# A change to a kernel

A Trainium2 kernel in raw Bass. Each change is traced through the code before it is run; then its result is given, and at the end why.

## The inputs

From the reference program:

~~~python
kernel_name = 'mk_gps_d1_gnn_r8_8fad8c'
~~~

The reference program's inputs, by name, type and shape:

~~~text
x: float32 [6250, 256]
src: int32 [200000]
dst: int32 [200000]
L0_gnn_W0: float32 [256, 256]
L0_gnn_att_src0: float32 [4, 64]
L0_gnn_att_dst0: float32 [4, 64]
L0_gnn_bias0: float32 [256]
L0_gnn_ln_g0: float32 [256]
L0_gnn_ln_b0: float32 [256]
L0_gnn_W1: float32 [256, 256]
L0_gnn_att_src1: float32 [4, 64]
L0_gnn_att_dst1: float32 [4, 64]
L0_gnn_bias1: float32 [256]
L0_gnn_ln_g1: float32 [256]
L0_gnn_ln_b1: float32 [256]
L0_gnn_W2: float32 [256, 256]
L0_gnn_att_src2: float32 [1, 256]
L0_gnn_att_dst2: float32 [1, 256]
L0_gnn_bias2: float32 [256]
L0_gnn_ln_g2: float32 [256]
L0_gnn_ln_b2: float32 [256]
L0_mix_Wqkv: float32 [768, 256]
L0_mix_ln1_g: float32 [256]
L0_mix_ln1_b: float32 [256]
L0_mix_W1: float32 [256, 256]
L0_mix_b1: float32 [256]
L0_mix_W2: float32 [256, 256]
L0_mix_b2: float32 [256]
L0_mix_ln2_g: float32 [256]
L0_mix_ln2_b: float32 [256]
L0_ffn_gamma: float32 [256]
L0_ffn_beta: float32 [256]
L0_ffn_Wr: float32 [256, 8]
L0_ffn_br: float32 [8]
L0_ffn_W1: float32 [8, 256, 512]
L0_ffn_b1: float32 [8, 512]
L0_ffn_W2: float32 [8, 512, 256]
L0_ffn_b2: float32 [8, 256]
~~~

## The kernel

This version passes the check below. Parts that the changes do not touch are left out, as marked.

~~~python
from contextlib import ExitStack
from itertools import zip_longest
import concourse.bass as bass
from concourse import mybir
F32 = mybir.dt.float32
BF16 = mybir.dt.bfloat16
I32 = mybir.dt.int32
ALU = mybir.AluOpType
ACT = mybir.ActivationFunctionType
AX = mybir.AxisListType
P = 128
N = 6250
# ... lines 13 to 17 left out
H = 4
D = C // H
RW = C + H
GE = 2 * P
GW = RW + H
TG = -(-E // GE)
WG = 10
WS = 2 * WG
NW = -(-(TG + NB - 1) // WG)
NG = NW * WG
# ... lines 28 to 33 left out
RING = 4
# ... lines 35 to 38 left out
    def add(self, ins):
        ins.then_inc(self.sem, 1)
        self.n += 1
# ... lines 42 to 49 left out
class Phase:
# ... lines 51 to 62 left out
    def ps(self, name, shape, dt=F32):
        return self.ctx.enter_context(self.nc.psum_tensor(f"{self.name}_{name}", shape, dt))
# ... lines 65 to 69 left out
def prepare_walk(nc, src, dst, st, dr):
    pad_rows = TG + 1
    with Phase(nc, "walk") as ph:
# ... lines 73 to 88 left out
        wordF = ph.sb("wordF", [P, NW, WG])
        wordS = ph.sb("wordS", [P, NW])
        pow2 = ph.sb("pow2", [P, WG])
# ... lines 92 to 102 left out
        before = ph.sb("before", [1, 2], BF16)
        ps_row = ph.ps("ps_row", [P, 2, 512])
        ps_col = ph.ps("ps_col", [P, 512])
        ps_tr = ph.ps("ps_tr", [P, 4, 512])
# ... lines 107 to 217 left out
        def _(v):
            ch = Chain(v, dve)
            v.memset(ones[:, :], 1.0).then_inc(iotas, 1)
            for n in range(1, WG):
# ... lines 222 to 243 left out
            rb = row_blk[:, 0:NG].rearrange("p (w g) -> p w g", g=WG)
            ch.add(v.tensor_copy(wordF[:, :, 0:1], rb[:, :, 0:1]))
            ch.link(v.tensor_tensor(wordF[:, :, 1:WG], rb[:, :, 1:WG], rb[:, :, 0:WG - 1], ALU.subtract))
            ch.link(v.tensor_tensor(wordF[:, :, 1:WG], wordF[:, :, 1:WG],
                                    pow2[:, 1:WG].unsqueeze(1).broadcast_to([P, NW, WG - 1]), ALU.mult))
# ... lines 249 to 325 left out
def over_ring(eng, step, peeled=1):
# ... lines 327 to 342 left out
def node_phase(nc, layer, st, io, dr):
    first, final = layer == 0, layer == 3
    acc, AD, own, terms = st["acc"], st["AD"], st["own"], st["terms"]
    with Phase(nc, f"node{layer}") as ph:
        X = ph.sb("X", [P, TILE_RING, C])
# ... lines 348 to 370 left out
        psA = [ph.ps(f"psA{k}", [P, 512]) for k in range(2)]
        psB = [ph.ps(f"psB{k}", [P, 512]) for k in range(2)]
        psW = ph.ps("psW", [P, 512])
        psS = ph.ps("psS", [P, 512])
# ... lines 375 to 467 left out
        def _(v):
# ... lines 469 to 482 left out
            if not first:
                sums = acc[:, :, 0:RW].rearrange("p b (h f) -> p b h f", h=H)[:, :, :, D]
                c0.add(v.tensor_tensor(tu[:, :, :], own[:, :, :], AD[:, :, :], ALU.add))
                c0.link(v.tensor_scalar(zr[:, :, :], sums, 0.5, 1.0, ALU.is_ge, ALU.subtract))
                c0.add(v.scalar_tensor_tensor(out=lr[:, :, :], in0=tu[:, :, :], scalar=SLOPE, in1=tu[:, :, :],
                                              op0=ALU.mult, op1=ALU.max))
                c0.link(v.scalar_tensor_tensor(out=most[:, :, :], in0=zr[:, :, :], scalar=BIG, in1=acc[:, :, RW:GW],
# ... lines 490 to 494 left out
                c0.link(v.tensor_tensor(zr[:, :, :], sums, es[:, 1, :, :], ALU.mult))
# ... lines 496 to 593 left out
                a.wait_ge(stats_ready, b + 1)
                a.activation(sd[:, slot, :], mv[:, slot, 1:2], ACT.Sqrt, bias=eps[:, :]).then_inc(sd_ready, 1)
            std(0, 0)
            def step(i, slot, last):
                b = TILE_RING * i + slot
                if not last:
                    std((slot + 1) % TILE_RING, b + 1)
                if final:
                    return
                a.wait_ge(turned, b + 3)
                a.wait_ge(projected, b + 1)
                a.activation(hT[:, slot, :, :].rearrange("p a b -> p (a b)"), psA[slot % 2][:, 0:C], ACT.Copy).then_inc(hT_ready, 1)
                if slot or not is_zero(i):
                    extend(i - (slot == 0), (slot - 1) % TILE_RING)
            def extend(i, slot):
                b = TILE_RING * i + slot
                a.wait_ge(projected, b + 3)
                if not is_zero(i):
                    a.wait_ge(ext_out[slot], 16 * i)
                scores = by_head(psB[slot % 2][:, 0:RW])[:, :, D]
                a.activation(AD[:, bass.ds(b, 1), :].rearrange("p a h -> p (a h)"), psB[slot % 2][:, RW:RW + H], ACT.Copy)
                a.activation(own[:, bass.ds(b, 1), :].rearrange("p a h -> p (a h)"), scores, ACT.Copy)
                a.activation(ext[:, slot, :], psB[slot % 2][:, 0:RW], ACT.Copy).then_inc(ext_ready, 1)
            over_ring(a, step, peeled=2)
            if not final:
                extend(NB // TILE_RING, 0)
        @block.tensor
        def _(pe):
            if final:
                return
            pe.sem_inc(turned, 2)
            pe.sem_inc(projected, 2)
            pe.wait_ge(weights_in, 16 * (1 + n_att))
            for k in range(2):
                for o in range(2):
                    mm = pe.transpose(psW[:, (o * 2 + k) * P:(o * 2 + k + 1) * P], W[:, k, o * P:(o + 1) * P], st["ident"][:, :])
            mm.then_inc(w_turned, 1)
            pe.wait_ge(wT_ready, 1)
            for k in range(2):
                for o in range(2):
                    mm = pe.matmul(psS[:, k * 2 * H:(k + 1) * 2 * H], WT[:, o, k * P:(k + 1) * P], att[:, o, :],
                                   start=(o == 0), stop=(o == 1))
            mm.then_inc(w_scored, 1)
            pe.wait_ge(wx_ready, 6)
            def step(i, slot, last):
                b = TILE_RING * i + slot
                pe.wait_ge(h_ready, b + 2)
                pe.wait_ge(hT_ready, b + 1)
                for k in range(2):
                    mm = pe.transpose(psA[slot % 2][:, k * P:(k + 1) * P], Hn[:, slot, k * P:(k + 1) * P], st["ident"][:, :])
                mm.then_inc(turned, 1)
                if slot or not is_zero(i):
                    project(b - 1, slot - 1)
            def project(b, slot):
                pe.wait_ge(hT_ready, b + 3)
                pe.wait_ge(ext_ready, b + 1)
                for k in range(2):
                    mm = pe.matmul(psB[slot % 2][:, 0:RW + H], hT[:, slot % TILE_RING, k, :], Wx[:, k, :], start=(k == 0), stop=(k == 1))
                mm.then_inc(projected, 1)
            over_ring(pe, step, peeled=2)
            project(NB - 1, 0)
def wait_past(eng, sem, count):
    if not isinstance(count, int) or count > 0:
        eng.wait_ge(sem, count)
# ... lines 658 to 665 stand in the diff
        G = [ph.sb(f"G{r}", [P, WS, GW]) for r in range(RING)]
        index = [ph.sb(f"index{r}", [P, WS], I32) for r in range(RING)]
        node = [ph.sb(f"node{r}", [P, WG, KEPT], BF16) for r in range(RING)]
        masks = ph.sb("masks", [P, RING, 1 + 3 * P], BF16)
        links = ph.sb("links", [P, RING, 2, WS], BF16)
        rels = ph.sb("rels", [P, WS * P], BF16)
        OHT = ph.sb("OHT", [P, WS, P], BF16)
        OH = ph.sb("OH", [P, WS, P])
        front = [ph.sb(f"front{r}", [P, P]) for r in range(RING)]
        alpha = [ph.sb(f"alpha{r}", [P, H, LANES]) for r in range(RING)]
        ad = ph.sb("ad", [P, H, WS])
        tu = ph.sb("tu", [P, H, WS])
        diff = ph.sb("diff", [P, H, WS])
        run = ph.sb("run", [P, P])
        seg = ph.sb("seg", [P, P])
        half = ph.sb("half", [P, P])
        greatest = ph.sb("greatest", [P, P])
        starts = ph.sb("starts", [P, LANES])
        ends = ph.sb("ends", [P, LANES])
        onto = ph.sb("onto", [P, 1 + WS])
        back = ph.sb("back", [P, LANES])
        left = ph.sb("left", [P, LANES])
        right = ph.sb("right", [P, LANES])
        leftT = ph.sb("leftT", [P, LANES])
        rightT = ph.sb("rightT", [P, LANES])
# ... lines 691 to 701 stand in the diff
        cleared = ph.sem("cleared")
        index_ready = ph.sem("index_ready")
        gathered = [ph.sem(f"gathered{r}") for r in range(RING)]
        masks_in = [ph.sem(f"masks_in{r}") for r in range(RING)]
        rels_in = ph.sem("rels_in")
        node_ready = ph.sem("node_ready")
        front_ready = ph.sem("front_ready")
        oht_ready = ph.sem("oht_ready")
        oh_ready = ph.sem("oh_ready")
        ad_spread = ph.sem("ad_spread")
        ad_ready = ph.sem("ad_ready")
        tu_ready = ph.sem("tu_ready")
        alpha_ready = ph.sem("alpha_ready")
        turned = ph.sem("turned")
        ran = ph.sem("ran")
        seg_ready = ph.sem("seg_ready")
        edges_turned = ph.sem("edges_turned")
        scanned = ph.sem("scanned")
        reach_ready = ph.sem("reach_ready")
        carried = ph.sem("carried")
        reach_turned = ph.sem("reach_turned")
        half_ready = ph.sem("half_ready")
        greatest_ready = ph.sem("greatest_ready")
        drop_ready = ph.sem("drop_ready")
        dropped_ready = ph.sem("dropped_ready")
        turned_back = ph.sem("turned_back")
        diff_ready = ph.sem("diff_ready")
        topped = ph.sem("topped")
        weights_ready = ph.sem("weights_ready")
        fade_spread = ph.sem("fade_spread")
        fade_ready = ph.sem("fade_ready")
        faded = ph.sem("faded")
        weighed = ph.sem("weighed")
        summed = ph.sem("summed")
        added = ph.sem("added")
        passed_pool = ph.sem("passed_pool")
        passed_sp = ph.sem("passed_sp")
# ... lines 739 to 746 stand in the diff
            rounds = (NW - ahead) // RING
            for w in range(-early, RING):
                step(w // RING, w % RING)
            with eng.Fori(1, rounds) as i:
                for n in range(RING):
                    step(i, n)
            for w in range(RING * rounds, NW):
                step(w // RING, w % RING)
        def later(i, n, k):
            return i + (n + k) // RING, (n + k) % RING
        def exists(i, n, k=0):
            return not isinstance(i, int) or 0 <= RING * i + n + k < NW
        def blocks_of(eng, w):
            word = eng.value_load(words[0:1, bass.ds(w, 1)], min_val=0, max_val=64 * 2 ** (WG - 1) - 1)
            b = eng.snap(word & 63)
            for g in range(WG):
                b = nc.s_assert_within(b, 0, NB - 1, skip_runtime_bounds_check_because=ROWS_SEEN)
                yield b
                if g < WG - 1:
                    b = eng.snap(b + ((word >> (6 + g)) & 1))
        @block.sync
        def _(sp):
            def load_masks(i, n):
                w = RING * i + n
                if not isinstance(w, int) or w >= RING:
                    wait_apart(sp, greatest_ready, w - RING + 1, passed_sp)
                for h in range(H):
                    sp.dma_start(masks[LANES * h:LANES * h + WS, n, 1:1 + 3 * P], dr["lanes"][bass.ds(w * WS, WS), :]
                                 ).then_inc(masks_in[n], 16)
                for h in range(H):
                    for k, row in ((0, LANES * h), (1, LANES * h + LANES - 1)):
                        sp.dma_start(links[row:row + 1, n, :, :], dr["links"][k:k + 1, :, bass.ds(w * WS, WS)]
                                     ).then_inc(masks_in[n], 16)
            def load_rels(i, n):
                w = RING * i + n
                if not isinstance(w, int) or w > 0:
                    wait_apart(sp, front_ready, w, passed_sp)
                    wait_apart(sp, oht_ready, 2 * w, passed_sp)
                sp.dma_start(rels[:, :], dr["rel"][bass.ds(w * WG, WG), :].rearrange("(a g) e -> a (g e)", a=1)
                             .broadcast_to([P, WS * P])).then_inc(rels_in, 16)
            load_rels(0, 0)
            sp.wait_ge(cleared, 2)
            for n in range(RING):
                load_masks(0, n)
            def step(i, n):
                if exists(i, n) and exists(i, n, RING):
                    load_masks(i + 1, n)
                if exists(i, n, RING):
                    load_rels(i + 1, n)
            over_windows(sp, step, RING, 3)
        @block.gpsimd
        def _(g):
            def step(i, n):
                w = RING * i + n
                g.wait_ge(index_ready, w + 1)
                for k in range(CHUNKS):
                    if not isinstance(i, int) or i > 0:
                        wait_apart(g, summed, WG * (w - RING) + 2 * k + 2, passed_pool)
                    for s in range(4 * k, 4 * k + 4):
                        g.indirect_dma_start(G[n][:, s, 0:RW], None, dr["rows"],
                                             bass.IndirectOffsetOnAxis(index[n][:, s:s + 1], 0)).then_inc(gathered[n], 16)
            over_windows(g, step, 0, 0)
        @block.scalar
        def _(a):
            def make_index(i, n):
                w = RING * i + n
                wait_past(a, gathered[n], 16 * WS * i)
                a.activation(index[n][:, :], srcT[:, bass.ds(w * WG, WG), :].rearrange("p g j -> p (g j)"), ACT.Copy
                             ).then_inc(index_ready, 1)
            def load_node(i, n):
                w = RING * i + n
                wait_past(a, ad_spread, w - RING + 1)
                for g, b in enumerate(blocks_of(a, w)):
                    ins = a.activation(node[n][:, g, :], terms[:, bass.ds(b, 1), :, :].rearrange("p a h k -> p (a h k)"), ACT.Copy)
                ins.then_inc(node_ready, 1)
            def exponentials(i, n):
                w = RING * i + n
                a.wait_ge(diff_ready, w + 1)
                wait_past(a, weighed, CHUNKS * w)
                a.activation(ps_w.rearrange("p s h -> p h s"), diff[:, :, :], ACT.Exp).then_inc(weights_ready, 1)
                a.activation(scores(n), diff[:, :, :], ACT.Exp).then_inc(weights_ready, 1)
            def fades(i, n):
                w = RING * i + n
                a.wait_ge(fade_spread, w + 1)
                if exists(i, n, 1):
                    a.wait_ge(turned, w + 2)
                wait_past(a, faded, w)
                a.activation(fade[:, :], ps_fade, ACT.Exp).then_inc(fade_ready, 1)
            for n in range(RING):
                make_index(0, n)
# ... lines 837 to 849 stand in the diff
                w = RING * i + n
# ... lines 851 to 856 stand in the diff
            def turn(i, n):
                w = RING * i + n
                pe.wait_ge(alpha_ready, w + 1)
                wait_past(pe, ran, w)
                wait_past(pe, fade_ready, w - 1)
                pe.transpose(ps_turn, alpha[n][:, :, :].rearrange("p h s -> p (h s)"), ident[:, :]).then_inc(turned, 1)
            def turn_back(i, n):
                w = RING * i + n
                pe.wait_ge(greatest_ready, w + 1)
                wait_past(pe, diff_ready, w)
                wait_past(pe, topped, w)
                pe.transpose(ps_back, greatest[:, :], ident[:, :]).then_inc(turned_back, 1)
            def spread_fade(i, n):
                w = RING * i + n
                pe.wait_ge(front_ready, w + 1)
# ... lines 872 to 877 stand in the diff
                for g in groups:
                    if g == 0:
                        pe.wait_ge(topped, w + 1)
# ... lines 881 to 910 stand in the diff
            v.memset(links[:, :, :, :], 0.0).then_inc(cleared, 1)
            for n in range(RING):
                v.memset(alpha[n][:, :, :], 0.0).then_inc(cleared, 1)
            v.memset(onto[:, 0:1], -BIG).then_inc(cleared, 1)
            v.memset(back[:, :], -BIG).then_inc(cleared, 1)
            v.memset(left[:, :], 0.0).then_inc(cleared, 1)
            v.memset(right[:, :], 0.0).then_inc(cleared, 1)
            v.tensor_copy(ps_iota, iota[:, :]).then_inc(cleared, 1)
            v.wait_ge(cleared, 2 + RING + 5)
            def turn_onehots(i, n):
                w = RING * i + n
                v.wait_ge(rels_in, 16 * w + 16)
                wait_past(v, fade_spread, w - RING + 1)
                v.tensor_scalar(front[n][:, :], ps_iota, rels[:, 0:1], None, ALU.is_equal).then_inc(front_ready, 1)
                wait_past(v, ad_spread, w)
                for c in range(2):
                    s = slice(c * WG, (c + 1) * WG)
                    v.tensor_scalar(OHT[:, s, :].rearrange("p s e -> p (s e)"), rels[:, c * WG * P:(c + 1) * WG * P], lane[:, 0:1],
                                    None, ALU.is_equal).then_inc(oht_ready, 1)
            def sum_ad(i, n):
                w = RING * i + n
                v.wait_ge(ad_spread, w + 1)
                v.tensor_reduce(ad[:, :, :], ps_ad[:, 0:WS * KEPT].rearrange("p (s h k) -> p h s k", h=H, k=3), AX.X, ALU.add
                                ).then_inc(ad_ready, 1)
            def sum_scores(i, n):
                w = RING * i + n
                v.wait_ge(ad_ready, w + 1)
                v.wait_ge(gathered[n], 16 * WS * i + 16 * WS)
                v.tensor_tensor(tu[:, :, :], ad[:, :, :], scores(n), ALU.add).then_inc(tu_ready, 1)
            def leak(i, n):
                w = RING * i + n
                v.wait_ge(tu_ready, w + 1)
                v.scalar_tensor_tensor(out=alpha[n][:, :, 0:WS], in0=tu[:, :, :], scalar=SLOPE, in1=tu[:, :, :],
                                       op0=ALU.mult, op1=ALU.max).then_inc(alpha_ready, 1)
            def scan_on(i, n):
                w = RING * i + n
                v.wait_ge(turned, w + 1)
                v.wait_ge(masks_in[n], 16 * 3 * H * i + 16 * 3 * H)
                wait_past(v, fade_ready, w)
                v.tensor_tensor_scan(run[:, :], masks[:, n, 0:P], ps_turn, -BIG, ALU.add, ALU.max).then_inc(ran, 1)
            def scan_back(i, n):
                w = RING * i + n
                v.wait_ge(ran, w + 1)
                v.tensor_tensor_scan(seg[:, ::-1], masks[:, n, 1:1 + P][:, ::-1], run[:, ::-1], -BIG, ALU.add, ALU.max
                                     ).then_inc(seg_ready, 1)
            def turn_edges(i, n):
                w = RING * i + n
                v.wait_ge(seg_ready, w + 1)
                v.transpose(starts[:, :], seg[:, 0:LANES]).then_inc(edges_turned, 1)
                v.transpose(ends[:, :], seg[:, P - LANES:P]).then_inc(edges_turned, 1)
            def scan_lanes(i, n):
                w = RING * i + n
                v.wait_ge(edges_turned, 2 * w + 2)
                wait_past(v, carried, w)
                v.tensor_tensor_scan(onto[:, 1:1 + WS], links[:, n, 0, :], ends[:, 0:WS], onto[:, 0:1], ALU.add, ALU.max
                                     ).then_inc(scanned, 1)
                v.tensor_tensor_scan(back[:, 0:WS][:, ::-1], links[:, n, 0, :][:, ::-1], starts[:, 0:WS][:, ::-1], -BIG,
                                     ALU.add, ALU.max).then_inc(scanned, 1)
            def reach(i, n):
                w = RING * i + n
                v.wait_ge(scanned, 2 * w + 2)
                v.tensor_tensor(left[:, 0:WS], onto[:, 0:WS], links[:, n, 1, :], ALU.add).then_inc(reach_ready, 1)
                v.tensor_tensor(right[:, 0:WS], back[:, 1:1 + WS], links[:, n, 1, :], ALU.add).then_inc(reach_ready, 1)
            def turn_reach(i, n):
                w = RING * i + n
                v.wait_ge(reach_ready, 2 * w + 2)
                v.transpose(leftT[:, :], left[:, :]).then_inc(reach_turned, 1)
                v.transpose(rightT[:, :], right[:, :]).then_inc(reach_turned, 1)
                v.tensor_copy(onto[:, 0:1], onto[:, WS:WS + 1]).then_inc(carried, 1)
            def join_left(i, n):
                w = RING * i + n
                v.wait_ge(reach_turned, 2 * w + 2)
                v.scalar_tensor_tensor(out=half[:, :], in0=masks[:, n, 1 + P:1 + 2 * P], scalar=leftT[:, LANES - 1:LANES],
                                       in1=seg[:, :], op0=ALU.add, op1=ALU.max).then_inc(half_ready, 1)
            def join_right(i, n):
                w = RING * i + n
                v.wait_ge(half_ready, w + 1)
                wait_past(v, turned_back, w)
                v.scalar_tensor_tensor(out=greatest[:, :], in0=masks[:, n, 1 + 2 * P:1 + 3 * P], scalar=rightT[:, 0:1],
                                       in1=half[:, :], op0=ALU.add, op1=ALU.max).then_inc(greatest_ready, 1)
            def drops(i, n):
                w = RING * i + n
                v.wait_ge(greatest_ready, w + 1)
                v.tensor_tensor(drop[:, :], leftT[:, LANES - 1:LANES], greatest[:, 0:1], ALU.subtract).then_inc(drop_ready, 1)
            def place_drops(i, n):
                w = RING * i + n
                v.wait_ge(drop_ready, w + 1)
                wait_past(v, fade_spread, w)
                v.tensor_scalar(dropped[:, :], heads[:, :], drop[:, 0:1], -1e4, ALU.mult, ALU.max).then_inc(dropped_ready, 1)
            def differences(i, n):
                w = RING * i + n
                v.wait_ge(turned_back, w + 1)
                wait_past(v, weights_ready, 2 * w)
                v.tensor_tensor(diff[:, :, :], alpha[n][:, :, 0:WS], live(ps_back), ALU.subtract).then_inc(diff_ready, 1)
            def tops(i, n):
                w = RING * i + n
                last = lastT[:, bass.ds(w * WG, WG), :].rearrange("p g j -> p (g j)").unsqueeze(2).broadcast_to([P, WS, H])
                v.tensor_tensor(G[n][:, :, RW:GW], live(ps_back).rearrange("p h s -> p s h"), last, ALU.mult).then_inc(topped, 1)
            def onehots(i, n, k):
                w = RING * i + n
                wait_past(v, summed, WG * (w - 1) + 2 * k + 2)
                rel = relT[:, bass.ds(w * WG + 2 * k, 2), :].rearrange("p g j -> p (g j)")
                v.tensor_tensor(OH[:, 4 * k:4 * k + 4, :], ps_iota.unsqueeze(1).broadcast_to([P, 4, P]),
                                rel.unsqueeze(2).broadcast_to([P, 4, P]), ALU.is_equal).then_inc(oh_ready, 1)
            def weigh(i, n, k):
                w = RING * i + n
                if k == 0:
                    v.wait_ge(weights_ready, 2 * w + 2)
                g4 = G[n][:, 4 * k:4 * k + 4, 0:RW].rearrange("p s (h f) -> p s h f", h=H)
                v.tensor_tensor(g4[:, :, :, 0:D], g4[:, :, :, 0:D], ps_w[:, 4 * k:4 * k + 4, :].unsqueeze(3).broadcast_to([P, 4, H, D]), ALU.mult
                                ).then_inc(weighed, 1)
            def fade_sums(i, n, b):
                w = RING * i + n
                v.wait_ge(fade_ready, w + 1)
                wait_past(v, added, WG * w)
                a = acc[:, bass.ds(b, 1), 0:RW].rearrange("p a (h f) -> p (a h) f", h=H)
                v.tensor_tensor(a, a, fade[:, :].unsqueeze(2).broadcast_to([P, H, D + 1]), ALU.mult).then_inc(faded, 1)
            def add(i, n, g, b):
                w = RING * i + n
                v.wait_ge(summed, WG * w + g + 1)
                if g == 0:
                    v.wait_ge(faded, w + 1)
# ... lines 1033 to 1109 stand in the diff
    with Phase(nc, name) as ph:
        stats = ph.sb("stats", [P, NB, 6])
        mv = ph.sb("mv", [P, NB, 2])
        sd = ph.sb("sd", [P, NB])
        rstd = ph.sb("rstd", [P, NB])
        eps = ph.sb("eps", [P, 1])
        vecs = ph.sb("vecs", [P, 2, C])
        if twice:
            var1 = ph.sb("var1", [P, NB])
            var2 = ph.sb("var2", [P, NB])
            sd2 = ph.sb("sd2", [P, NB])
            rstd2 = ph.sb("rstd2", [P, NB])
            var1_ready = ph.sem("var1_ready")
            var2_ready = ph.sem("var2_ready")
            sd2_ready = ph.sem("sd2_ready")
            rstd2_ready = ph.sem("rstd2_ready")
        eps_set = ph.sem("eps_set")
        vecs_in = ph.sem("vecs_in")
        stats_done = ph.sem("stats_done")
        moments = ph.sem("moments")
        sd_ready = ph.sem("sd_ready")
        rstd_ready = ph.sem("rstd_ready")
        centred = ph.sem("centred")
        scaled = ph.sem("scaled")
        block = ph.block()
        @block.sync
        def _(sp):
            if gain is not None:
                for n, vec in enumerate((gain, offset)):
                    sp.dma_start(vecs[:, n, :], broadcast_row(vec)).then_inc(vecs_in, 16)
        @block.gpsimd
        def _(g):
            g.memset(eps[:, :], LN_EPS).then_inc(eps_set, 1)
        @block.scalar
        def _(a):
            a.wait_ge(eps_set, 1)
            a.wait_ge(moments, NB)
            a.activation(sd[:, :], mv[:, :, 1], ACT.Sqrt, bias=eps[:, :]).then_inc(sd_ready, 1)
            if twice:
                a.wait_ge(var2_ready, 1)
                a.activation(sd2[:, :], var2[:, :], ACT.Sqrt, bias=eps[:, :]).then_inc(sd2_ready, 1)
        @block.vector
        def _(v):
            for b in range(NB):
                v.bn_stats(stats[:, b, :], buf[:, b, :]).then_inc(stats_done, 1)
            v.wait_ge(stats_done, NB)
            for b in range(NB):
                v.bn_aggr(mv[:, b, :], stats[:, b, :]).then_inc(moments, 1)
            v.wait_ge(sd_ready, 1)
            v.reciprocal(rstd[:, :], sd[:, :]).then_inc(rstd_ready, 1)
            v.wait_ge(rstd_ready, 1)
            if twice:
                v.tensor_tensor(var1[:, :], mv[:, :, 1], rstd[:, :], ALU.mult).then_inc(var1_ready, 1)
                v.wait_ge(var1_ready, 1)
                v.tensor_tensor(var2[:, :], var1[:, :], rstd[:, :], ALU.mult).then_inc(var2_ready, 1)
                v.wait_ge(sd2_ready, 1)
                v.reciprocal(rstd2[:, :], sd2[:, :]).then_inc(rstd2_ready, 1)
                v.wait_ge(rstd2_ready, 1)
                v.tensor_tensor(rstd[:, :], rstd[:, :], rstd2[:, :], ALU.mult).then_inc(rstd_ready, 1)
                v.wait_ge(rstd_ready, 2)
            if gain is None:
                for b in range(NB):
                    v.tensor_scalar(buf[:, b, :], buf[:, b, :], mv[:, b, 0:1], rstd[:, b:b + 1],
                                    ALU.subtract, ALU.mult).then_inc(scaled, 1)
# ... lines 1174 to 1208 left out
def turn_weights(nc, name, w_dram, out, ident):
    rows = w_dram.shape[0]
    with Phase(nc, name) as ph:
        w = ph.sb("w", [P, rows // P, C])
        ps = [ph.ps(f"ps{k}", [P, 512]) for k in range(2)]
# ... lines 1214 to 1221 left out
        def _(pe):
            pe.wait_ge(w_in, 16)
            for r in range(rows // P):
                if r >= 2:
                    pe.wait_ge(copied, r - 1)
                for k in range(2):
                    mm = pe.transpose(ps[r % 2][:, k * P:(k + 1) * P], w[:, r, k * P:(k + 1) * P], ident[:, :])
                mm.then_inc(turned, 1)
        @block.vector
        def _(v):
            for r in range(rows // P):
                v.wait_ge(turned, r + 1)
                v.tensor_copy(out[:, :, r * P:(r + 1) * P], ps[r % 2][:, 0:C].rearrange("p (k o) -> p k o", k=2)
# ... lines 1235 to 1244 left out
def turn_tile(pe, stage, half, ps, ident):
    for k in range(2):
        mm = pe.transpose(ps[:, k * P:(k + 1) * P], stage[:, half, k * P:(k + 1) * P], ident[:, :])
    return mm
def mix_keys(nc, st, XN, WT, KV, xslot):
    ident = st["ident"]
    VW = P + 2
    with Phase(nc, "keys") as ph:
# ... lines 1253 to 1258 left out
        psA = [ph.ps(f"psA{k}", [P, 512]) for k in range(2)]
        psK = [ph.ps(f"psK{k}", [P, 512]) for k in range(2)]
        psV = [ph.ps(f"psV{k}", [P, 512]) for k in range(2)]
# ... lines 1262 to 1376 left out
def mix_queries(nc, st, XN, WT, KV):
    ident = st["ident"]
    with Phase(nc, "queries") as ph:
# ... lines 1380 to 1386 left out
        psA = [ph.ps(f"psA{k}", [P, 512]) for k in range(2)]
        psQ = [ph.ps(f"psQ{k}", [P, 512]) for k in range(2)]
        psT = [ph.ps(f"psT{k}", [P, 512]) for k in range(2)]
# ... lines 1390 to 1490 left out
def mix_mlp(nc, st, io, XN, W1T, W2T):
    ident = st["ident"]
    with Phase(nc, "mlp") as ph:
# ... lines 1494 to 1499 left out
        psA = [ph.ps(f"psA{k}", [P, 512]) for k in range(2)]
        psH = [ph.ps(f"psH{k}", [P, 512]) for k in range(2)]
        psY = [ph.ps(f"psY{k}", [P, 512]) for k in range(2)]
# ... lines 1503 to 1510 left out
        added = ph.sem("added")
# ... lines 1512 to 1575 left out
        def _(v):
            v.sem_inc(biased, 2)
            v.sem_inc(added, 1)
            v.wait_ge(biases_in, 32)
            def step(i, half, last):
                b = 2 * i + half
                v.wait_ge(y_ready, b + 3)
                v.wait_ge(added, b + 1)
# ... lines 1584 to 1586 left out
                v.tensor_tensor(tile_of(XN, b), tile_of(XN, b), t[:, half, :], ALU.add).then_inc(added, 1)
            over_tiles(v, step)
            v.wait_ge(added, NB + 1)
# ... lines 1590 to 1593 left out
def route(nc, st, io, XN, W1, W2, b1, b2, wts, slots, owner, dr):
    ident, iota = st["ident"], st["iota"]
    with Phase(nc, "route") as ph:
# ... lines 1597 to 1623 left out
        psA = [ph.ps(f"psA{k}", [P, 512]) for k in range(2)]
        psL = [ph.ps(f"psL{k}", [P, 512]) for k in range(2)]
        psR = ph.ps("psR", [P, 512])
        psC = ph.ps("psC", [P, 512])
# ... lines 1628 to 1639 left out
        topped = ph.sem("topped")
# ... lines 1641 to 1709 left out
        def _(v):
# ... lines 1711 to 1718 left out
            for b in range(NB):
                v.max(top[:, b, :], lg[:, b, :]).then_inc(topped, 1)
            v.wait_ge(topped, NB)
# ... lines 1722 to 1768 left out
def experts(nc, st, W1, W2, b1, b2, owner, dr):
    ident = st["ident"]
    with Phase(nc, "experts") as ph:
        X = ph.sb("X", [P, TILE_RING, C])
# ... lines 1773 to 1777 left out
        psX = [ph.ps(f"psX{k}", [P, 512]) for k in range(2)]
        psH = [ph.ps(f"psH{k}", [P, 512]) for k in range(2)]
        psT = [ph.ps(f"psT{k}", [P, 512]) for k in range(2)]
        psY = [ph.ps(f"psY{k}", [P, 512]) for k in range(2)]
# ... lines 1782 to 1955 left out
def build(nc, io, out):
# ... lines 1957 to 1964 left out
    with ExitStack() as ctx:
# ... lines 1966 to 1968 left out
        with ExitStack() as inner:
# ... lines 1970 to 1993 left out
            st["acc"] = sbi("acc", [P, NB, GW])
# ... lines 1995 to 2034 left out
~~~

## The check

Each version is built for the chip and then run in the instruction-level simulator with its race detector on. The run must end, and the outputs must be finite and agree with the reference within bounds. A version can fail by a data race, a semaphore race, a deadlock, NaN or inf, wrong values, a read of memory that it has not written, or a refusal by the build. The simulator fills memory that was never written with NaN and refuses most reads of bytes that still belong to an earlier tile.

## Change 1, to the kernel above

~~~diff
--- before.py
+++ after.py
@@ -658,8 +658,7 @@
 def edge_phase(nc, layer, st, dr):
     acc, terms, ident, iota, lane, heads = (st[n] for n in ("acc", "terms", "ident", "iota", "lane", "heads"))
     srcT, relT, lastT, words = (st[n] for n in ("srcT", "relT", "lastT", "words"))
-    BANKS = 3
-    BANK_OF = (0, 1, 2, 0, 1, 2, 0, 1, 2, 1)
+    BANKS = 5
     CHUNKS = WG // 2
     KEPT = 3 * H
     with Phase(nc, f"edges{layer}") as ph:
@@ -691,11 +690,9 @@
         drop = ph.sb("drop", [P, 1])
         dropped = ph.sb("dropped", [P, H])
         fade = ph.sb("fade", [P, H])
-        ps_x = ph.ps("ps_x", [P, 512])
-        ps_turn, ps_fade = ps_x[:, 0:P], ps_x[:, P:P + H]
-        ps_m = ph.ps("ps_m", [P, 512])
-        ps_back = ps_m[:, 0:P]
-        ps_ad = ph.ps("ps_ad", [P, 512])
+        ps_s = ph.ps("ps_s", [P, 512])
+        ps_turn, ps_back, ps_fade = ps_s[:, 0:P], ps_s[:, P:2 * P], ps_s[:, 2 * P:2 * P + H]
+        ps_ad = ps_s[:, 512 - WS * KEPT:512]
         ps_o = [ph.ps(f"ps_o{k}", [P, 512]) for k in range(BANKS)]
         ps_iota = ph.ps("ps_iota", [P, 512])[:, 0:P]
         ps_w = ph.ps("ps_w", [P, 512])[:, 0:WS * H].rearrange("p (s h) -> p s h", h=H)
@@ -739,8 +736,6 @@
         block = ph.block()
         def scores(n):
             return G[n][:, :, 0:RW].rearrange("p s (h f) -> p s h f", h=H)[:, :, :, D].rearrange("p s h -> p h s")
-        def since_bank(g):
-            return next(d for d in range(1, WG + 1) if BANK_OF[(g - d) % WG] == BANK_OF[g])
         def live(ap):
             return ap.rearrange("p (h s) -> p h s", h=H)[:, :, 0:WS]
         def over_windows(eng, step, ahead, early):
@@ -837,13 +832,15 @@
             for n in range(RING):
                 load_node(0, n)
             def step(i, n):
+                if exists(i, n, 1 + RING):
+                    make_index(*later(i, n, 1 + RING))
+                if exists(i, n, 1):
+                    exponentials(*later(i, n, 1))
                 if exists(i, n) and exists(i, n, RING):
-                    make_index(i + 1, n)
                     load_node(i + 1, n)
                 if exists(i, n, 1):
-                    exponentials(*later(i, n, 1))
                     fades(*later(i, n, 1))
-            over_windows(a, step, RING, 1)
+            over_windows(a, step, 1 + RING, 1)
         @block.tensor
         def _(pe):
             def spread_ad(i, n):
@@ -851,6 +848,7 @@
                 pe.wait_ge(oht_ready, 2 * w + 2)
                 pe.wait_ge(node_ready, w + 1)
                 wait_past(pe, ad_ready, w)
+                wait_past(pe, ran, w)
                 for s in range(WS):
                     mm = pe.matmul(ps_ad[:, s * KEPT:(s + 1) * KEPT], OHT[:, s, :], node[n][:, s // 2, :], start=True, stop=True)
                 mm.then_inc(ad_spread, 1)
@@ -872,6 +870,9 @@
                 pe.wait_ge(dropped_ready, w + 1)
                 wait_past(pe, fade_ready, w)
                 wait_past(pe, ran, w + 1)
+                pe.wait_ge(topped, w + 1)
+                if exists(i, n, 1):
+                    pe.wait_ge(ad_ready, w + 2)
                 pe.matmul(ps_fade, front[n][:, :], dropped[:, :], start=True, stop=True).then_inc(fade_spread, 1)
             def sums(i, n, groups):
                 w = RING * i + n
@@ -881,30 +882,28 @@
                     if g % 2 == 0:
                         pe.wait_ge(oh_ready, CHUNKS * w + g // 2 + 1)
                         pe.wait_ge(weighed, CHUNKS * w + g // 2 + 1)
-                    wait_past(pe, added, WG * w + g + 1 - since_bank(g))
+                    wait_past(pe, added, WG * w + g + 1 - BANKS)
                     for j in range(2):
-                        mm = pe.matmul(ps_o[BANK_OF[g]][:, 0:GW], OH[:, 2 * g + j, :], G[n][:, 2 * g + j, :],
+                        mm = pe.matmul(ps_o[g % BANKS][:, 0:GW], OH[:, 2 * g + j, :], G[n][:, 2 * g + j, :],
                                        start=(j == 0), stop=(j == 1))
                     mm.then_inc(summed, 1)
             def step(i, n):
                 here = exists(i, n)
                 if here:
-                    sums(i, n, range(0, 1))
-                if exists(i, n, 2):
-                    spread_ad(*later(i, n, 2))
-                if here:
-                    sums(i, n, range(1, 5))
-                if exists(i, n, 1):
-                    turn_back(*later(i, n, 1))
-                if here:
-                    sums(i, n, range(5, 7))
+                    sums(i, n, range(0, 5))
                 if exists(i, n, 1):
                     spread_fade(*later(i, n, 1))
                 if exists(i, n, 2):
                     turn(*later(i, n, 2))
                 if here:
-                    sums(i, n, range(7, 10))
-            over_windows(pe, step, 2, 2)
+                    sums(i, n, range(5, 9))
+                if exists(i, n, 3):
+                    spread_ad(*later(i, n, 3))
+                if here:
+                    sums(i, n, range(9, 10))
+                if exists(i, n, 2):
+                    turn_back(*later(i, n, 2))
+            over_windows(pe, step, 3, 3)
         @block.vector
         def _(v):
             v.memset(masks[:, :, :], 0.0).then_inc(cleared, 1)
@@ -1033,77 +1032,76 @@
                 else:
                     v.wait_ge(added, WG * w + g)
                 a = acc[:, bass.ds(b, 1), :].rearrange("p a c -> p (a c)")
-                v.tensor_tensor(a, a, ps_o[BANK_OF[g]][:, 0:GW], ALU.add).then_inc(added, 1)
+                v.tensor_tensor(a, a, ps_o[g % BANKS][:, 0:GW], ALU.add).then_inc(added, 1)
             def step(i, n):
                 here, one, two, three = (exists(i, n, k) for k in range(4))
                 next1, next2, next3 = (later(i, n, k) for k in range(1, 4))
                 blocks = blocks_of(v, RING * i + n) if here else None
+                if one:
+                    differences(*next1)
+                    tops(*next1)
                 if two:
                     sum_ad(*next2)
+                    sum_scores(*next2)
+                    leak(*next2)
                 if here:
+                    onehots(i, n, 4)
                     b = next(blocks)
                     fade_sums(i, n, b)
                     add(i, n, 0, b)
-                if two:
-                    sum_scores(*next2)
-                if here:
-                    weigh(i, n, 2)
-                if two:
-                    leak(*next2)
-                if here:
                     add(i, n, 1, next(blocks))
-                    onehots(i, n, 4)
-                    add(i, n, 2, next(blocks))
+                if one:
+                    weigh(*next1, 0)
                 if three:
                     turn_onehots(*next3)
                 if here:
-                    weigh(i, n, 3)
+                    add(i, n, 2, next(blocks))
                     add(i, n, 3, next(blocks))
                 if one:
+                    weigh(*next1, 1)
                     onehots(*next1, 0)
-                    differences(*next1)
-                    tops(*next1)
+                if two:
+                    scan_on(*next2)
                 if here:
                     add(i, n, 4, next(blocks))
-                    weigh(i, n, 4)
+                if two:
+                    scan_back(*next2)
+                if here:
                     add(i, n, 5, next(blocks))
+                if two:
+                    turn_edges(*next2)
+                if one:
+                    weigh(*next1, 2)
+                if two:
+                    scan_lanes(*next2)
                 if one:
                     onehots(*next1, 1)
                 if two:
-                    scan_on(*next2)
+                    reach(*next2)
                 if here:
                     add(i, n, 6, next(blocks))
                 if two:
-                    scan_back(*next2)
-                if one:
-                    weigh(*next1, 0)
-                if two:
-                    turn_edges(*next2)
+                    turn_reach(*next2)
                 if here:
                     add(i, n, 7, next(blocks))
                 if two:
-                    scan_lanes(*next2)
+                    join_left(*next2)
+                if one:
+                    weigh(*next1, 3)
+                if two:
+                    join_right(*next2)
+                    drops(*next2)
+                    place_drops(*next2)
                 if one:
                     onehots(*next1, 2)
-                if two:
-                    reach(*next2)
                 if here:
                     add(i, n, 8, next(blocks))
-                if two:
-                    turn_reach(*next2)
                 if one:
-                    weigh(*next1, 1)
-                if two:
-                    join_left(*next2)
+                    weigh(*next1, 4)
                 if here:
                     add(i, n, 9, next(blocks))
-                if two:
-                    join_right(*next2)
                 if one:
                     onehots(*next1, 3)
-                if two:
-                    drops(*next2)
-                    place_drops(*next2)
             over_windows(v, step, 3, 3)
             v.wait_ge(added, WG * NW)
 def normalize_tiles(nc, name, buf, gain, offset, twice=False):
~~~

### Trace

Step 1. The hunks in order.
- Bank constants: `BANKS` goes from 3 to 5, and `BANK_OF` is dropped.
- PSUM: `ps_x`, `ps_m` and `ps_ad` become one bank `ps_s`, with turn at 0:128, back at 128:256, fade at 256:260 and ad at 272:512.
- `since_bank` is removed.
- Scalar step: `make_index` runs 5 windows ahead, `exponentials` moves before `load_node`, and the `ahead` argument is 5.
- `spread_ad` gains a wait on `ran`. `spread_fade` gains waits on `topped` and `ad_ready`.
- `sums` uses `ps_o[g % BANKS]` and waits `added` at `WG*w + g + 1 - BANKS`.
- Tensor step: reordered, `spread_ad` 3 ahead, `turn_back` 2 ahead, peel 3/3.
- Vector step: reordered. All `weigh` chunks now run one window ahead.

Step 2. Space and shapes. The banks are `ps_s` 1, `ps_o` 5, `ps_iota` 1 and `ps_w` 1, which makes 8, as before (3+3+2). WS*KEPT = 20*12 = 240, and 512-240 = 272, beyond fade's end at 260. The last `spread_ad` matmul writes columns 500:512 and stays in the bank. `ps_ad[:, 0:WS*KEPT]` takes all 240 columns. Nothing overlaps.

Step 3. Does a `start=True` write destroy a neighbour in `ps_s`? The Trainium skill's page on PSUM says the first matmul of a group clears written bits over the bank, not data. Every group in `ps_s` is one matmul or a transpose, so no open sum loses its bits. The data of ps_back survives a later write to ps_fade.

Step 4. The real risk is a collision: the same page counts any two engines on one bank and quadrant, reads included. Tensor order in step w: sums 0-4(w), `spread_fade`(w+1), `turn`(w+2), sums 5-8(w), `spread_ad`(w+3), sums 9(w), `turn_back`(w+2). Take w = 10.
- Vector: `differences`(11) waits `turned_back` 12, the last tensor item of step 9. `tops`(11) and `sum_ad`(12) follow it on the same in-order queue, so none of them starts during `turn_back`(11) or `spread_ad`(12).
- `spread_fade`(11) waits `topped` 12 and `ad_ready` 13, so all three reads are over.
- `turn`(12) is behind it on the tensor queue.
- `fades`(11) on scalar waits `fade_spread` 12 and `turned` 13, so both tensor writes are done.
- `scan_on`(12) waits `turned` 13 and `fade_ready` 12. The scalar read precedes the vector read.
- `spread_ad`(13) waits `ran` 13, which is `scan_on`(12).
- `turn_back`(12) waits `greatest_ready` 13, later still.
The chain is closed for a middle window.

Step 5. The first windows. Tensor step -3: `spread_ad`(0) waits `oht_ready` 2 and `node_ready` 1. Vector step -2 has no `differences`, so is `sum_ad`(0) exposed? It waits `ad_spread` 1. The next tensor write, `turn`(0), waits `alpha_ready` 1, which follows `sum_ad`(0) through `ad_ready` and `tu_ready`. `spread_ad`(1) waits `ad_ready` 1 and `ran` 1. `turn_back`(0) waits `greatest_ready` 1. Step -1: `differences`(0) waits `turned_back` 1, `sum_ad`(1) waits `ad_spread` 2, and `spread_fade`(0) waits `topped` 1 and `ad_ready` 2. `turn`(1) follows, then `fades`(0) with `turned` 2, then `scan_on`(1) with `fade_ready` 1. Ordered.

Step 6. The last windows. In step NW-3, `spread_fade`(NW-2) waits `ad_ready` NW, the final `sum_ad`. `turn`(NW-1), `fades`(NW-2), `scan_on`(NW-1) and `turn_back`(NW-1) keep the chain. In step NW-2, `spread_fade`(NW-1) skips the `ad_ready` wait since `exists` is false, and keeps `topped` NW. `fades`(NW-1) has no later turn and no vector reader beside it. No missing count is awaited.

Step 7. Peeling. In `over_windows` the loop's greatest w is RING*rounds-1 ≤ NW-ahead-1. Tensor reaches w+3 with ahead 3; scalar reaches w+5 with ahead 5. `later(-1,1,3)` gives (0,0) and `later(-1,3,5)` gives (1,0). Windows 0-3 get their index from the prologue, and steps -1 on supply 4, 5 and up to NW-1, each once.

Step 8. Could the earlier `make_index` overwrite a live index or block scalar? `make_index`(w+5) waits `gathered` for all gathers up to window w+1 in that slot. The next increment needs `index_ready` w+6, from this very instruction, so the wait has one meaning. Gather(w+1) waits `summed` of window w-3, whose exponentials are past. At step -1 it waits gather(0), which needs only `index_ready` 1. No cycle.

Step 9. Is vector's `weigh`(w+1,0) able to wait for ever? It wants `weights_ready` 2w+4. `exponentials`(w+1) needs `diff_ready` w+2, given at the head of the step, and `weighed` 5(w+1), complete at step w-1. Ahead of it in scalar is `fades`(w), needing `fade_spread` w+1 from tensor step w-1, `turned` w+2 and `faded` w, all reachable without vector step w. ps_w is rewritten only after all five `weigh` of the previous window.

Step 10. Vector against tensor inside step w. `scan_on`(w+2) stands before add 4 and needs `turn`(w+2) and `fades`(w+1). Tensor must first pass sums 0-4(w): one-hots k=0..2 and weights from step w-1, and `added` at most 10w. `spread_fade`(w+1) needs `dropped_ready` w+2 from step w-1. `fades`(w+1) needs `faded` w+1, issued early. Add 5 needs sums 5, which wants `added` 10w+1. Sums 8 wants `added` 10w+4 and one-hot k=4, placed at the head of the step. Add 9 needs `spread_ad`(w+3): `turn_onehots`(w+3) is before add 2, `node_ready` w+4 comes from scalar step w-1, and `ran` w+3 precedes add 4. `turn_back`(w+2) needs `join_right`, itself waiting `turned_back` w+2 from step w-1. No loop.

Step 11. Counting order. `oh_ready` rises as (w,4), (w+1,0)..(w+1,3), and `weighed` as k=0..4 per window, so the sums' counts name the right chunks. `onehots`(w,4) waits `summed` 10w, and `onehots`(w+1,k) waits 10w+2k+2; k=3 stands after add 9. For `ps_o`, group g reuses the bank of g-5, and `added` 10w+g-4 says that group was drained; 10 is a multiple of 5, so the rotation is seamless.

Step 12. Same-engine reads after writes in the new adjacency: `sum_scores` waits `ad_ready`, `leak` waits `tu_ready`, `drops` waits `greatest_ready`, `place_drops` waits `drop_ready` and `fade_spread` w+2 (that is `spread_fade`(w+1), done). `front[(w-1)%4]` is rewritten after `fade_spread` w. `tops` writes G columns RW:GW after `summed` of window w-3 was seen by the adds. Each `tensor_tensor` still has at most one PSUM input. The body of `wait_apart` is left out, but its calls are unchanged.

Step 13. Weighing. No fault was found. The riskiest access is the scalar read of `ps_fade` in a bank also read by vector and written by tensor. It is closed by `pe.wait_ge(ad_ready, w + 2)` with `topped` before it, and by `wait_past(v, fade_ready, w)` and `wait_past(pe, ran, w)` after it. The forecast is a pass, with some doubt left for the unseen helper.

Verdict before the run: it passes the check (chance of passing: 90 in 100).

### Result

The version passed the check. It also gave the right result on a Trainium2 chip.

## Why change 1 passed

A near version failed with a data race:

~~~text
PsumBankConflict: PSUM bank conflict (core 0): PE WRITE(edges0_ps_s) and the earlier DVE READ(edges0_ps_s) both use PSUM bank 0, partitions 0-31, and nothing orders them: the earlier instruction is DVE instruction #1459 and engine PE is only synchronized with DVE instructions through #1458.
Prior Instruction I-7624 : DVE TensorReduce wait:S[edges0_ad_spread]>=2 out=[dt.float32@edges0_ad_set:[[80, 128], [1, 80]]] in=[dt.float32@edges0_ps_s_set+272:[[512, 128], [3, 4], [12, 20], [1, 3]]] op=AluOpType.add axis=AxisListType.X  update:S[edges0_ad_ready]++1
[cut]
~~~

From that version to this one:

~~~diff
--- before.py
+++ after.py
@@ -872,4 +872,6 @@
                 wait_past(pe, ran, w + 1)
                 pe.wait_ge(topped, w + 1)
+                if exists(i, n, 1):
+                    pe.wait_ge(ad_ready, w + 2)
                 pe.matmul(ps_fade, front[n][:, :], dropped[:, :], start=True, stop=True).then_inc(fade_spread, 1)
             def sums(i, n, groups):
~~~

The weakest place is the shared bank `ps_s`: the tensor engine writes it, while vector and scalar read it. The PSUM skill page states the deciding rule, and the message applies it: two engines on one bank and quadrant must be ordered, even at different columns.

In vector step -1 the order is `differences(0)`, `tops(0)`, `sum_ad(1)`. The near version's `spread_fade(0)` waited `topped` 1 but not `ad_ready` 2. Its message shows a vector TensorReduce that waits `ad_spread` >= 2 and reads `ps_s` from column 272, which is `sum_ad(1)`. The tensor engine was synchronized only through #1458, likely `tops(0)`, while the reduce is #1459. The printed part of the message gives the unordered write only as a PE write to `edges0_ps_s`; it is likely the `ps_fade` matmul. `turn(1)` does wait for `alpha_ready`, but it comes after that matmul.

`pe.wait_ge(ad_ready, w + 2)` puts the reduce before the write. The other accesses are chained: `fades` waits `fade_spread` and `turned`, `scan_on` waits `fade_ready`, `spread_ad` waits `ran`, and `turn_back` waits `greatest_ready`. In the last window the wait is skipped, and no later `sum_ad` exists. The right result on the chip was reported separately from the simulator pass.

The trace in hindsight. The forecast was right. Step 4 decided it: for window 11 it has `spread_fade` wait `topped` 12 and `ad_ready` 13 before writing a bank that vector reads. Step 5 gives the very pair of the near run, `ad_spread` 2 for `sum_ad(1)` and `ad_ready` 2 for `spread_fade(0)`. Step 6 correctly lets the wait lapse at window NW-1. Step 12 leaves the body of `wait_apart` unseen; the pass settles that doubt for the simulator's check of this version.

To carry over. When PSUM tiles of several stages are merged into one bank, list every read and write of that bank by each engine in issue order, and check that each write waits for the last read by another engine, including reads of other columns issued just after the one already waited for.
